# A change to a kernel

A Trainium2 kernel in Tile for eight cores. Each change is traced through the code before it is run; then its result is given, and at the end why.

## The reference

~~~python
import numpy as np
import jax
import jax.numpy as jnp
def _softmax(x, axis=-1):
    return jax.nn.softmax(x, axis=axis)
def _gelu(x):
    return jax.nn.gelu(x, approximate=True)
def _silu(x):
    return jax.nn.silu(x)
def _sigmoid(x):
    return jax.nn.sigmoid(x)
def _layernorm(x, axis=-1, eps=1e-05):
    m = jnp.mean(x, axis=axis, keepdims=True)
    v = jnp.var(x, axis=axis, keepdims=True)
    return (x - m) / jnp.sqrt(v + eps)
def _scatter_add(tgt, idx, src, axis=0):
    return tgt.at[idx].add(src)
def _segment_sum(src, seg, n):
    return jax.ops.segment_sum(src, seg, n)
kernel_name = 'mk_seq_postln_d1_jaxref_r2_bc0283'
def setup_float32(seed: int=0):
    np.random.seed(seed)
    _w = jnp.asarray
    def _L0_attn_setup():
        import jax, jax.numpy as jnp
        import numpy as np
        import math
        HIDDEN = 512
        N_HEADS = 16
        HEAD = HIDDEN // N_HEADS
        key = jax.random.key(0)
        k1, k2, k3 = jax.random.split(key, 3)
        encodings = jax.random.normal(k1, (2, 1024, HIDDEN), dtype=jnp.float32)
        W_attn = jax.random.normal(k2, (HIDDEN, 3 * HIDDEN), dtype=jnp.float32) * 0.02
        b_attn = jnp.zeros((3 * HIDDEN,), dtype=jnp.float32)
        W_out = jax.random.normal(k3, (HIDDEN, HIDDEN), dtype=jnp.float32) * 0.02
        b_out = jnp.zeros((HIDDEN,), dtype=jnp.float32)
        return {'encodings': encodings, 'W_attn': W_attn, 'b_attn': b_attn, 'W_out': W_out, 'b_out': b_out}
    _L0_attn_in = _L0_attn_setup()
    def _L0_ffn_setup():
        import jax, jax.numpy as jnp
        import numpy as np
        CAPACITY_FACTOR = 0.5
        key = jax.random.key(0)
        ks = jax.random.split(key, 5)
        B, S, D, F = (4, 2048, 512, 2048)
        scale_in = 1.0 / np.sqrt(D)
        scale_ff = 1.0 / np.sqrt(F)
        return {'hidden_states': jax.random.normal(ks[0], (B, S, D), dtype=jnp.float32), 'w_router': jax.random.normal(ks[1], (D,), dtype=jnp.float32) * scale_in, 'W1': jax.random.normal(ks[2], (D, F), dtype=jnp.float32) * scale_in, 'b1': jnp.zeros((F,), dtype=jnp.float32), 'W2': jax.random.normal(ks[3], (F, D), dtype=jnp.float32) * scale_ff, 'b2': jnp.zeros((D,), dtype=jnp.float32)}
    _L0_ffn_in = _L0_ffn_setup()
    _d = {'L0_attn_encodings': _L0_attn_in['encodings'], 'L0_attn_W_attn': _L0_attn_in['W_attn'], 'L0_attn_b_attn': _L0_attn_in['b_attn'], 'L0_attn_W_out': _L0_attn_in['W_out'], 'L0_attn_b_out': _L0_attn_in['b_out'], 'L0_ffn_w_router': _L0_ffn_in['w_router'], 'L0_ffn_W1': _L0_ffn_in['W1'], 'L0_ffn_b1': _L0_ffn_in['b1'], 'L0_ffn_W2': _L0_ffn_in['W2'], 'L0_ffn_b2': _L0_ffn_in['b2']}
    _x0 = _d['L0_attn_encodings']
    _d['L0_attn_encodings'] = jax.random.normal(jax.random.fold_in(jax.random.key(0), 1), (8, 1024, 512), dtype=_x0.dtype)
    del _x0
    return _d
def reference_float32(L0_attn_encodings, L0_attn_W_attn, L0_attn_b_attn, L0_attn_W_out, L0_attn_b_out, L0_ffn_w_router, L0_ffn_W1, L0_ffn_b1, L0_ffn_W2, L0_ffn_b2):
    def _L0_attn_ref(encodings, W_attn, b_attn, W_out, b_out):
        import jax, jax.numpy as jnp
        import numpy as np
        import math
        HIDDEN = 512
        N_HEADS = 16
        HEAD = HIDDEN // N_HEADS
        b, n, _ = encodings.shape
        qkv = encodings @ W_attn + b_attn
        q, k, v = jnp.split(qkv, 3, axis=-1)
        def to_heads(t):
            return t.reshape(b, n, N_HEADS, HEAD).transpose(0, 2, 1, 3)
        q, k, v = (to_heads(q), to_heads(k), to_heads(v))
        scores = jnp.einsum('bhki,bhqi->bhkq', k, q) / math.sqrt(HEAD)
        mask = jnp.arange(n)[:, None] <= jnp.arange(n)[None, :]
        scores = jnp.where(mask, scores, jnp.float32(-10000.0))
        attn = jax.nn.softmax(scores, axis=2)
        combined = jnp.einsum('bhkq,bhkl->bhql', attn, v)
        out = combined.transpose(0, 2, 1, 3).reshape(b, n, HIDDEN)
        return out @ W_out + b_out
    def _L0_ffn_ref(hidden_states, w_router, W1, b1, W2, b2):
        import jax, jax.numpy as jnp
        import numpy as np
        CAPACITY_FACTOR = 0.5
        B, S, D = hidden_states.shape
        k = int(S * CAPACITY_FACTOR)
        scores = jnp.einsum('bsd,d->bs', hidden_states, w_router)
        top_scores, top_idx = jax.lax.top_k(scores, k)
        weights = jax.nn.sigmoid(top_scores)
        selected = jnp.take_along_axis(hidden_states, top_idx[:, :, None], axis=1)
        h = jax.nn.gelu(jnp.einsum('bkd,df->bkf', selected, W1) + b1)
        processed = jnp.einsum('bkf,fd->bkd', h, W2) + b2
        update = weights[:, :, None] * processed
        def scatter_one(xb, ib, ub):
            return xb.at[ib].add(ub)
        output = jax.vmap(scatter_one)(hidden_states, top_idx, update)
        return output
    x = L0_attn_encodings
    x = _layernorm(x + _L0_attn_ref(x, L0_attn_W_attn, L0_attn_b_attn, L0_attn_W_out, L0_attn_b_out), axis=-1)
    x = _layernorm(x + _L0_ffn_ref(x, L0_ffn_w_router, L0_ffn_W1, L0_ffn_b1, L0_ffn_W2, L0_ffn_b2), axis=-1)
    return x
_drawn_inputs = setup_float32
def setup_float32(seed=0):
    import zlib
    import numpy as np
    out = dict(_drawn_inputs(seed))
    spreads = {'L0_attn_b_attn': (0.0, 0.1),
     'L0_attn_b_out': (0.0, 0.1),
     'L0_ffn_b1': (0.0, 0.513),
     'L0_ffn_b2': (0.0, 0.358)}
    factors = {'L0_attn_W_attn': 2.955}
    for name, (base, spread) in spreads.items():
        noise = np.random.default_rng([zlib.crc32(name.encode()), seed]).standard_normal(out[name].shape)
        drawn = base * np.exp(spread * noise) if base else spread * noise
        out[name] = jnp.asarray(drawn.astype(out[name].dtype))
    for name, factor in factors.items():
        out[name] = (out[name] * factor).astype(out[name].dtype)
    return out
def setup_inputs():
    return {k: jnp.asarray(v).astype(jnp.bfloat16) for k, v in setup_float32(0).items()}
def reference(**inputs):
    out = reference_float32(**{k: v.astype(jnp.float32) for k, v in inputs.items()})
    return jax.tree.map(lambda v: v.astype(jnp.bfloat16), out)
~~~

## The kernel

This version passes the check below.

~~~python
import math
from collections import deque
from contextlib import ExitStack
from concourse import bass, mybir
from concourse.libnrt import CoreAddress, get_dma_mask_from_physical, logical_to_physical_core_id
BF = mybir.dt.bfloat16
F32 = mybir.dt.float32
F16 = mybir.dt.float16
I32 = mybir.dt.int32
U32 = mybir.dt.uint32
AF = mybir.ActivationFunctionType
ALU = mybir.AluOpType
AX = mybir.AxisListType
ENG = mybir.EngineType
P = 128
B, S, D, F = 8, 1024, 512, 2048
H, HD = 16, 32
KD = D // P
NT = S // P
CW = 256
NCH = S // CW
FT = F // P
KSEL = S // 2
NW = KSEL // P
EPS = 1e-5
WIN = [(0, 128), (128, 256), (256, 384), (384, 1024)]
def input_shard_spec():
    return {"L0_attn_encodings": (("core_a", "core_b", "hbm"), None, None)}
def route(arm):
    r = arm.logical % 8
    root = logical_to_physical_core_id(arm.logical - r, arm.node_id_4)
    to = CoreAddress.from_physical(root)
    return r, dict(pid=to.pnc, routing_id=to.rid,
                   dma_engine_mask=get_dma_mask_from_physical(arm.pa.phys, root))
def arrivals(arm):
    root = logical_to_physical_core_id(arm.logical, arm.node_id_4)
    return sum(get_dma_mask_from_physical(
        logical_to_physical_core_id(arm.logical + r, arm.node_id_4), root).bit_count() for r in range(1, 8))
def kernel(tc, ins, outs):
    nc = tc.nc
    x = ins["L0_attn_encodings"]
    wa, ba = ins["L0_attn_W_attn"], ins["L0_attn_b_attn"]
    wo, bo = ins["L0_attn_W_out"], ins["L0_attn_b_out"]
    wr = ins["L0_ffn_w_router"]
    w1, b1 = ins["L0_ffn_W1"], ins["L0_ffn_b1"]
    w2, b2 = ins["L0_ffn_W2"], ins["L0_ffn_b2"]
    out = outs[0]
    groups = [list(range(8))]
    fin = nc.dram_tensor("fin", [S, D], BF)
    x1d = nc.dram_tensor("x1d", [S, D], BF)
    land = nc.dram_tensor("land", [B, S, D], BF)
    es = ExitStack()
    cst = es.enter_context(tc.sbuf_pool(name="cst", bufs=1))
    wrk = es.enter_context(tc.sbuf_pool(name="wrk", bufs=2))
    psS = es.enter_context(tc.psum_pool(name="psS", bufs=3))
    psA = es.enter_context(tc.psum_pool(name="psA", bufs=1))
    psF = es.enter_context(tc.psum_pool(name="psF", bufs=1))
    es_att = ExitStack()
    att = es_att.enter_context(tc.sbuf_pool(name="att", bufs=1))
    ep = es_att.enter_context(tc.sbuf_pool(name="ep", bufs=10))
    def sc(name, shape, dt):
        return cst.tile(shape, dt, name=name)
    def sa(name, shape, dt):
        return att.tile(shape, dt, name=name)
    xn = sa("xn", [P, NT, D], BF)
    xT = sa("xT", [P, KD, S], BF)
    Wa = sa("Wa", [P, KD, 3 * D], BF)
    Wo = sc("Wo", [P, KD, D], BF)
    W1 = sc("W1", [P, KD, F], BF)
    W2 = sc("W2", [P, FT, D], BF)
    QK = sa("QK", [P, 2, KD, S], BF)
    V = sa("V", [P, NT, H, HD + 1], BF)
    x1b = sc("x1b", [P, NT, D], BF)
    xv = x[0].rearrange("(t p) d -> p t d", p=P)
    wav = wa[:, :].rearrange("(k p) n -> p k n", p=P)
    brow = sc("brow", [28, P], BF)
    nc.gpsimd.dma_start(out=brow[0:12, :], in_=ba[:].rearrange("(r c) -> r c", c=P))
    nc.gpsimd.dma_start(out=brow[12:28, :], in_=b1[:].rearrange("(r c) -> r c", c=P))
    nc.sync.dma_start(out=xn[:, 0:2, :], in_=xv[:, 0:2, :])
    for n0 in (0, D, 2 * D, CW, D + CW, 2 * D + CW):
        nc.sync.dma_start(out=Wa[:, :, n0:n0 + CW], in_=wav[:, :, n0:n0 + CW])
    nc.sync.dma_start(out=xn[:, 2:4, :], in_=xv[:, 2:4, :])
    nc.sync.dma_start(out=xn[:, 4:8, :], in_=xv[:, 4:8, :])
    nc.sync.dma_start(out=Wo[:], in_=wo[:, :].rearrange("(k p) n -> p k n", p=P))
    wrb = sc("wrb", [P, D], BF)
    nc.sync.dma_start(out=wrb[:], in_=wr[:].partition_broadcast(P))
    bob = sc("bob", [P, D], BF)
    nc.sync.dma_start(out=bob[:], in_=bo[:].partition_broadcast(P))
    b2b = sc("b2b", [P, D], BF)
    nc.sync.dma_start(out=b2b[:], in_=b2[:].partition_broadcast(P))
    nc.sync.dma_start(out=W1[:], in_=w1[:, :].rearrange("(k p) n -> p k n", p=P))
    nc.sync.dma_start(out=W2[:], in_=w2[:, :].rearrange("(k p) n -> p k n", p=P))
    idb = sc("idb", [P, P], BF)
    nc.vector.memset(idb[:], 1.0)
    nc.gpsimd.affine_select(out=idb[:], in_=idb[:], pattern=[[1, P]], compare_op=ALU.is_equal,
                            fill=0.0, base=0, channel_multiplier=-1)
    idf = sc("idf", [P, P], F32)
    nc.vector.tensor_copy(idf[:], idb[:])
    tri = sc("tri", [P, P], BF)
    nc.vector.memset(tri[:], 1.0)
    nc.gpsimd.affine_select(out=tri[:], in_=tri[:], pattern=[[1, P]], compare_op=ALU.is_gt,
                            fill=0.0, base=0, channel_multiplier=-1)
    ones = sc("ones", [P, P], BF)
    nc.vector.memset(ones[:], 1.0)
    nc.vector.memset(V[:, :, :, HD:HD + 1], 1.0)
    iof = sa("iof", [P, KSEL], F32)
    nc.gpsimd.iota(iof[:], pattern=[[1, KSEL]], base=0, channel_multiplier=0,
                   allow_small_or_imprecise_dtypes=True)
    ioh = sc("ioh", [P, KSEL], F16)
    nc.vector.tensor_copy(ioh[:], iof[:])
    mhalf = sc("mhalf", [P, 2], F32)
    nc.vector.memset(mhalf[:], -0.5)
    pay = sc("pay", [P, NT, 4], BF)
    pidx = sc("pidx", [P, NT, 2], F32)
    nc.gpsimd.iota(pidx[:, :, 0], pattern=[[1, NT]], base=0, channel_multiplier=0,
                   allow_small_or_imprecise_dtypes=True)
    nc.gpsimd.iota(pidx[:, :, 1], pattern=[[0, NT]], base=0, channel_multiplier=1,
                   allow_small_or_imprecise_dtypes=True)
    nc.vector.tensor_copy(pay[:, :, 0:2], pidx[:])
    wsum = sc("wsum", [P, 1], F32)
    nc.vector.reduce_sum(wsum[:], wrb[:], axis=AX.X)
    bias = sc("bias", [P, D], F32)
    bT = sc("bT", [P, 28], F32)
    bTb = sc("bTb", [P, 28], BF)
    R = sc("R", [P, NT, H], F32)
    s_col = sc("s_col", [P, NT], F32)
    s_row = sc("s_row", [P, S], F32)
    C = sc("C", [P, NT, S], BF)
    def load_xT(t, pool=None, tag="f"):
        pt = (pool or psF).tile([P, KD, P], BF, name="ptx", tag=tag)
        for d in range(KD):
            nc.tensor.transpose(pt[:, d, :], xn[:, t, d * P:(d + 1) * P], idb[:])
        nc.vector.tensor_copy(xT[:, :, t * P:(t + 1) * P], pt[:])
    def qk_mm(ps, g, c0):
        for which in range(2):
            for d in range(KD):
                nc.tensor.matmul(ps[:, which * CW:(which + 1) * CW],
                                 Wa[:, d, which * D + g * P: which * D + (g + 1) * P],
                                 xT[:, d, c0:c0 + CW], start=(d == 0), stop=(d == KD - 1))
    def qk_out(ps, g, c0):
        nc.vector.tensor_tensor(QK[:, :, g, c0:c0 + CW], ps.rearrange("p (w c) -> p w c", w=2),
                                bT[:, g:g + 5:4].unsqueeze(2).to_broadcast([P, 2, CW]), ALU.add)
    def qk(g, j):
        ps = psF.tile([P, 512], F32, name="psqm", tag="f")
        qk_mm(ps[:], g, j * CW)
        qk_out(ps[:], g, j * CW)
    def v_mm(ps, t):
        for d in range(KD):
            nc.tensor.matmul(ps, xT[:, d, t * P:(t + 1) * P], Wa[:, d, 2 * D:3 * D],
                             start=(d == 0), stop=(d == KD - 1))
    def vproj(t):
        ps = psF.tile([P, 512], F32, name="psv", tag="f")
        v_mm(ps[:], t)
        nc.vector.tensor_copy(V[:, t, :, 0:HD], ps[:].rearrange("p (h e) -> p h e", h=H))
    scale = 1.0 / math.sqrt(HD)
    E = {}
    def score_unit(j, g, u):
        c0 = j * CW
        diag = u == j
        st = [psS.tile([P, 2, 512], F32, name=f"ps{a}", tag="s") for a in range(2)]
        for kk in range(2):
            kt = 2 * u + kk
            q0 = P if (diag and kk) else 0
            w = CW - q0
            for h in range(4):
                hs = slice(HD * h, HD * (h + 1))
                nc.tensor.matmul(st[h // 2][:, h % 2, kk * CW: kk * CW + w],
                                 QK[hs, 1, g, kt * P:(kt + 1) * P], QK[hs, 0, g, c0 + q0:c0 + CW],
                                 start=True, stop=True)
        n = 384 if diag else 512
        for a in range(2):
            e = ep.tile([P, 2, 512], BF, name="e", tag="e")
            nc.scalar.activation(e[:, :, 0:n], st[a][:, :, 0:n], AF.Exp, scale=scale)
            if diag:
                m = e[:, :, :].rearrange("p h (b c) -> p h b c", c=CW)[:, :, :, 0:P]
                nc.gpsimd.affine_select(out=m, in_=m, pattern=[[0, 2], [0, 2], [1, P]],
                                        compare_op=ALU.is_ge, fill=0.0, base=0, channel_multiplier=-1)
            E[j, g, u, a] = e
    AV = {}
    def av_unit(j, g, u, first, last):
        if first:
            AV[j, g] = psA.tile([P, 2, 4, HD + 1], F32, name="av", tag="a")
        av = AV[j, g]
        todo = [(kk, qi, h) for kk in range(2) for h in range(4) for qi in range(2)
                if not (u == j and kk == 1 and qi == 0)]
        for i, (kk, qi, h) in enumerate(todo):
            off = CW if (u == j and kk == 1) else kk * CW + qi * P
            nc.tensor.matmul(av[:, qi, h, :], E[j, g, u, h // 2][:, h % 2, off:off + P],
                             V[:, 2 * u + kk, 4 * g + h, :], start=(first and i == 0),
                             stop=(last and i == len(todo) - 1), skip_group_check=True)
        if last:
            rl = R[:, 2 * j:2 * j + 2, 4 * g:4 * g + 4]
            nc.vector.reciprocal(rl, av[:, :, :, HD])
            nc.vector.tensor_tensor(
                on[j][:, :, g * P:(g + 1) * P].rearrange("p q (h e) -> p q h e", h=4), av[:, :, :, 0:HD],
                rl.unsqueeze(3).to_broadcast([P, 2, 4, HD]), ALU.mult)
    on, OT, rs, mv, sr = {}, {}, {}, {}, {}
    def o_transpose(j, g):
        pt = psF.tile([P, 2, P], BF, name="pto", tag="f")
        for qi in range(2):
            nc.tensor.transpose(pt[:, qi, :], on[j][:, qi, g * P:(g + 1) * P], idb[:])
        nc.vector.tensor_copy(OT[j][:, g, :], pt[:].rearrange("p q c -> p (q c)"))
    def out_proj(j, qi):
        if qi == 0:
            mv[j] = wrk.tile([P, 2, 2], F32, name="mv", tag="mv")
            sr[j] = wrk.tile([P, 2], F32, name="sr", tag="sr")
        t = 2 * j + qi
        xr = wrk.tile([P, D], F32, name="xr", tag="xr")
        nc.gpsimd.tensor_tensor(xr[:], xn[:, t, :], bias[:], ALU.add)
        ps = psF.tile([P, 512], F32, name="pso", tag="f")
        for g in range(KD):
            nc.tensor.matmul(ps[:], OT[j][:, g, qi * P:(qi + 1) * P], Wo[:, g, :],
                             start=(g == 0), stop=(g == KD - 1))
        r = wrk.tile([P, D], F32, name="r", tag="r", bufs=4)
        rs[j, qi] = r
        nc.vector.tensor_tensor(r[:], ps[:], xr[:], ALU.add)
        st = wrk.tile([P, 6], F32, name="st", tag="st")
        nc.vector.bn_stats(st[:], r[:])
        nc.vector.bn_aggr(mv[j][:, qi, :], st[:])
        junk = wrk.tile([P, D], F32, name="junk", tag="junk", bufs=1)
        nc.vector.scalar_tensor_tensor(junk[:], r[:], 1.0, wrb[:], ALU.mult, ALU.mult,
                                       accum_out=sr[j][:, qi:qi + 1])
        if qi == 1:
            norm(j)
    finr = fin[:, :].rearrange("(t p) d -> p t d", p=P)
    x1r = x1d[:, :].rearrange("(t p) d -> p t d", p=P)
    def norm(j):
        mean, var = mv[j][:, :, 0], mv[j][:, :, 1]
        t1 = wrk.tile([P, 2], F32, name="t1", tag="t1")
        rstd = wrk.tile([P, 2], F32, name="rstd", tag="rstd")
        nb = wrk.tile([P, 2], F32, name="nb", tag="nb")
        nc.vector.tensor_scalar(t1[:], var, EPS, None, ALU.add)
        nc.gpsimd.tensor_tensor(rstd[:], t1[:], mhalf[:], ALU.pow)
        nc.vector.tensor_scalar(nb[:], mean, wsum[:], None, ALU.mult)
        nc.vector.tensor_tensor(sr[j][:], sr[j][:], nb[:], ALU.subtract)
        nc.vector.tensor_tensor(sr[j][:], sr[j][:], rstd[:], ALU.mult)
        nc.vector.tensor_scalar(s_col[:, 2 * j:2 * j + 2], sr[j][:], 3e38, -3e38, ALU.min, ALU.max)
        for qi in range(2):
            nc.vector.tensor_scalar(x1b[:, 2 * j + qi, :], rs[j, qi][:], mean[:, qi:qi + 1],
                                    rstd[:, qi:qi + 1], ALU.subtract, ALU.mult)
        nc.sync.dma_start(out=x1r[:, 2 * j:2 * j + 2, :], in_=x1b[:, 2 * j:2 * j + 2, :])
        a = wrk.tile([P, 2], F32, name="a", tag="a")
        t2 = wrk.tile([P, 2], F32, name="t2", tag="t2")
        base = wrk.tile([P, 2, D], BF, name="base", tag="base")
        nc.gpsimd.tensor_tensor(t2[:], rstd[:], rstd[:], ALU.mult)
        nc.gpsimd.tensor_tensor(t2[:], t2[:], var, ALU.mult)
        nc.gpsimd.tensor_scalar(t2[:], t2[:], EPS / 4, None, ALU.add)
        nc.gpsimd.tensor_tensor(t2[:], t2[:], mhalf[:], ALU.pow)
        nc.gpsimd.tensor_tensor(a[:], t2[:], rstd[:], ALU.mult)
        nb2 = wrk.tile([P, 2], F32, name="nb2", tag="nb2")
        nc.gpsimd.tensor_tensor(nb2[:], mean, a[:], ALU.mult)
        nc.gpsimd.tensor_scalar(nb2[:], nb2[:], -1.0, None, ALU.mult)
        for qi in range(2):
            nc.gpsimd.tensor_scalar(base[:, qi, :], rs[j, qi][:], a[:, qi:qi + 1], nb2[:, qi:qi + 1],
                                    ALU.mult, ALU.add)
        nc.sync.dma_start(out=finr[:, 2 * j:2 * j + 2, :], in_=base[:])
    def compare(j):
        pr = psF.tile([P, 2, P], F32, name="psr", tag="f")
        for qi in range(2):
            nc.tensor.transpose(pr[:, qi, :], s_col[:, 2 * j + qi:2 * j + qi + 1].to_broadcast([P, P]), idf[:])
        c0 = j * CW
        nc.vector.tensor_copy(s_row[:, c0:c0 + CW], pr[:].rearrange("p q c -> p (q c)"))
        for u in range(2 * j + 2):
            su = s_col[:, u:u + 1]
            if u < 2 * j:
                nc.vector.tensor_scalar(C[:, u, c0:c0 + CW], s_row[:, c0:c0 + CW], su, None, ALU.is_le)
                continue
            if u > 0:
                nc.vector.tensor_scalar(C[:, u, 0:u * P], s_row[:, 0:u * P], su, None, ALU.is_lt)
            dg = s_row[:, u * P:(u + 1) * P]
            dd = C[:, u, u * P:(u + 1) * P]
            nc.vector.scalar_tensor_tensor(dd, dg, su, tri[:], ALU.is_le, ALU.mult)
            nc.vector.scalar_tensor_tensor(dd, dg, su, dd, ALU.is_lt, ALU.max)
            if u == 2 * j:
                nc.vector.tensor_scalar(C[:, u, (u + 1) * P:(u + 2) * P], s_row[:, (u + 1) * P:(u + 2) * P],
                                        su, None, ALU.is_le)
    def setup():
        pb = psF.tile([P, 512], F32, name="psb", tag="f")
        for g in range(KD):
            nc.tensor.matmul(pb[:], bTb[:, 8 + g:9 + g].to_broadcast([P, P]), Wo[:, g, :],
                             start=(g == 0), stop=(g == KD - 1))
        nc.vector.tensor_tensor(bias[:], pb[:], bob[:], ALU.add)
    units = [(j, g, u) for j in range(NCH) for g in range(KD) for u in [j] + list(range(j))]
    with es, tc.manual_schedule(engines={ENG.PE}):
        pt = psF.tile([P, 28], BF, name="ptb", tag="f")
        nc.tensor.transpose(pt[:], brow[:], idb[0:28, 0:28])
        nc.vector.tensor_copy(bT[:], pt[:])
        nc.vector.tensor_copy(bTb[:], pt[:])
        for t in range(2):
            load_xT(t, psA, "a") if t else load_xT(t)
        for gp in range(2):
            ps = psS.tile([P, 2, 512], F32, name="psq", tag="s")
            for b in range(2):
                qk_mm(ps[:, b, :], 2 * gp + b, 0)
            for b in range(2):
                qk_out(ps[:, b, :], 2 * gp + b, 0)
            if gp == 0:
                score_unit(*units[0])
        for t in range(2):
            vproj(t)
        must, extra = deque(), deque()
        for j in range(NCH):
            on[j] = wrk.tile([P, 2, D], BF, name="on", tag="on")
            OT[j] = wrk.tile([P, KD, CW], BF, name="OT", tag="OT")
            n_here = (j + 1) * KD
            if j + 1 < NCH:
                for t in (2 * j + 2, 2 * j + 3):
                    must.append(lambda t=t: load_xT(t))
                for g in range(KD):
                    must.append(lambda g=g, j=j: qk(g, j + 1))
                    if g < 2:
                        must.append(lambda t=2 * j + 2 + g: vproj(t))
            if j == 0:
                must.append(setup)
            for i in range(n_here):
                n = sum((k + 1) * KD for k in range(j)) + i
                if n + 1 < len(units):
                    score_unit(*units[n + 1])
                for _ in range(-(-len(must) // max(1, n_here - 1 - i))):
                    if must:
                        must.popleft()()
                for _ in range(2):
                    if extra and extra[0][0] <= n:
                        extra.popleft()[1]()
                if n >= 1:
                    pj, pg, pu = units[n - 1]
                    last = units[n][:2] != (pj, pg)
                    av_unit(pj, pg, pu, pu == pj, last)
                    if last:
                        extra.append((n + 1, lambda j=pj, g=pg: o_transpose(j, g)))
                        if pg == KD - 1:
                            for qi in range(2):
                                extra.append((n + 2 + qi, lambda j=pj, qi=qi: out_proj(j, qi)))
                            extra.append((n + 6, lambda j=pj: compare(j)))
        av_unit(*units[-1], units[-1][2] == units[-1][0], True)
        while extra:
            extra.popleft()[1]()
        o_transpose(NCH - 1, KD - 1)
        for qi in range(2):
            out_proj(NCH - 1, qi)
        compare(NCH - 1)
        es_att.close()
        gt = sc("gt", [P, NT], F32)
        nc.scalar.activation(gt[:], s_col[:], AF.Tanh, scale=0.5)
        nc.vector.tensor_scalar(gt[:], gt[:], 0.25, 0.25, ALU.mult, ALU.add)
        nc.vector.tensor_copy(pay[:, :, 2], gt[:])
        nc.vector.tensor_tensor(pay[:, :, 3], gt[:], pay[:, :, 2], ALU.subtract)
        rp = psF.tile([P, NT], F32, name="rp", tag="f")
        for i in range(NT):
            for u in range(NT):
                nc.tensor.matmul(rp[:, i:i + 1], C[:, u, i * P:(i + 1) * P], ones[:, 0:1],
                                 start=(u == 0), stop=(u == NT - 1))
        sel = sc("sel", [P, NT], BF)
        nc.vector.tensor_scalar(sel[:], rp[:], float(KSEL), None, ALU.is_lt)
        pp_ = psA.tile([P, NT], F32, name="pp_", tag="a")
        nc.tensor.matmul(pp_[:], tri[:], sel[:], start=True, stop=False)
        for t in range(NT - 1):
            nc.tensor.matmul(pp_[:, t + 1:], ones[:], sel[:, t:t + 1].to_broadcast([P, NT - 1 - t]),
                             start=False, stop=(t == NT - 2))
        place = sc("place", [P, NT], F32)
        nc.vector.scalar_tensor_tensor(place[:], sel[:], -4096.0, pp_[:], ALU.mult, ALU.add)
        nc.vector.tensor_scalar(place[:], place[:], 4096.0, None, ALU.add)
        PM = C[:, :, 0:KSEL]
        ffn = es.enter_context(tc.sbuf_pool(name="ffn", bufs=2))
        def onehot(w):
            for t in range(NT):
                nc.vector.tensor_scalar(PM[:, t, w * P:(w + 1) * P], ioh[:, w * P:(w + 1) * P],
                                        place[:, t:t + 1], None, ALU.is_equal)
        info = {}
        def fetch(w):
            ws = slice(w * P, (w + 1) * P)
            pp = psF.tile([P, 4], F32, name="pp", tag="f")
            for t in range(NT):
                nc.tensor.matmul(pp[:], PM[:, t, ws], pay[:, t, :], start=(t == 0), stop=(t == NT - 1))
            pl = ffn.tile([P, 4], F32, name="pl", tag="pl", bufs=NW)
            nc.vector.tensor_copy(pl[:], pp[:])
            gate = ffn.tile([P, 1], F32, name="gate", tag="gate", bufs=NW)
            nc.vector.tensor_tensor(gate[:], pl[:, 2:3], pl[:, 3:4], ALU.add)
            idx = ffn.tile([P, 1], I32, name="idx", tag="idx", bufs=NW)
            nc.vector.scalar_tensor_tensor(idx[:], pl[:, 0:1], float(P), pl[:, 1:2], ALU.mult, ALU.add)
            xs = ffn.tile([P, D], BF, name="xs", tag="xs", bufs=NW)
            nc.gpsimd.indirect_dma_start(
                out=xs[:], out_offset=None, in_=x1d[:, :],
                in_offset=bass.IndirectOffsetOnAxis(ap=idx[:].bitcast(U32), axis=0))
            info[w] = gate, idx, xs
        def rows_T(w):
            xsT = ffn.tile([P, KD, P], BF, name="xsT", tag="xsT")
            if w == 0:
                pt = psA.tile([P, KD, P], F32, name="ptg", tag="a")
                for d in range(KD):
                    for t in range(NT):
                        nc.tensor.matmul(pt[:, d, :], x1b[:, t, d * P:(d + 1) * P], PM[:, t, 0:P],
                                         start=(t == 0), stop=(t == NT - 1))
            else:
                pt = psF.tile([P, KD, P], BF, name="ptg", tag="f")
                for d in range(KD):
                    nc.tensor.transpose(pt[:, d, :], info[w][2][:, d * P:(d + 1) * P], idb[:])
            nc.vector.tensor_copy(xsT[:], pt[:])
            return xsT
        hT = {}
        def up(w, xsT):
            hT[w] = ffn.tile([P, FT, P], BF, name="hT", tag="hT")
            for f8 in range(2):
                hp = psS.tile([P, 2, 512], F32, name="hp", tag="s")
                for ff in range(8):
                    f = f8 * 8 + ff
                    o = hp[:, ff // 4, (ff % 4) * P:(ff % 4 + 1) * P]
                    for d in range(KD):
                        nc.tensor.matmul(o, W1[:, d, f * P:(f + 1) * P], xsT[:, d, :],
                                         start=(d == 0), stop=(d == KD - 1))
                for ff in range(8):
                    f = f8 * 8 + ff
                    o = hp[:, ff // 4, (ff % 4) * P:(ff % 4 + 1) * P]
                    nc.scalar.activation(hT[w][:, f, :], o, AF.Gelu_apprx_tanh, bias=bT[:, 12 + f:13 + f])
        def down(w):
            gate, idx, xs = info[w]
            xb = ffn.tile([P, D], F32, name="xb", tag="xb")
            nc.vector.scalar_tensor_tensor(xb[:], b2b[:], gate[:], xs[:], ALU.mult, ALU.add)
            yp = psA.tile([P, 512], F32, name="yp", tag="a")
            for f in range(FT):
                nc.tensor.matmul(yp[:], hT[w][:, f, :], W2[:, f, :], start=(f == 0), stop=(f == FT - 1))
            u_ = ffn.tile([P, D], F32, name="u_", tag="u_")
            nc.vector.scalar_tensor_tensor(u_[:], yp[:], gate[:], xb[:], ALU.mult, ALU.add)
            st = ffn.tile([P, 6], F32, name="st2", tag="st")
            mv2 = ffn.tile([P, 2], F32, name="mv2", tag="mv2")
            nc.vector.bn_stats(st[:], u_[:])
            nc.vector.bn_aggr(mv2[:], st[:])
            t1 = ffn.tile([P, 1], F32, name="t12", tag="t12")
            nc.vector.tensor_scalar(t1[:], mv2[:, 1:2], EPS / 4, None, ALU.add)
            nc.gpsimd.tensor_tensor(t1[:], t1[:], mhalf[:, 0:1], ALU.pow)
            yb = ffn.tile([P, D], BF, name="yb", tag="yb")
            nc.vector.tensor_scalar(yb[:], u_[:], mv2[:, 0:1], t1[:], ALU.subtract, ALU.mult)
            nc.gpsimd.indirect_dma_start(
                out=fin[:, :], out_offset=bass.IndirectOffsetOnAxis(ap=idx[:].bitcast(U32), axis=0),
                in_=yb[:], in_offset=None)
            a, b = WIN[w]
            for arm in tc.SwitchCoreId([ENG.Pool, ENG.SP], n=128):
                r, to = route(arm)
                if r:
                    cc.remote_dma(land[r, a:b, :], fin[a:b, :], remote_sem=cc.sems[w], **to)
                    continue
                nc.sync.dma_start(out=out[0, a:b, :], in_=fin[a:b, :])
                if w == 0:
                    cc.wait_entry_barrier(synchronizes=[land[:, :, :]])
                cc.wait_inc(cc.sems[w], arrivals(arm), acquire=[land[:, :, :]])
                nc.sync.dma_start(out=out[1:, a:b, :], in_=land[1:, a:b, :])
        with tc.collective(replica_groups=groups, shared_outs=[land[:, :, :]], sems=NW) as cc:
            onehot(0)
            xT0 = rows_T(0)
            fetch(0)
            for w in range(1, NW):
                onehot(w)
                fetch(w)
            up(0, xT0)
            for w in range(1, NW):
                up(w, rows_T(w))
                down(w - 1)
            down(NW - 1)
~~~

## The check

Each version is built for the chip and then run in the instruction-level simulator with its race detector on. The run must end, and the outputs must be finite and agree with the reference within bounds. A version can fail by a data race, a semaphore race, a deadlock, NaN or inf, wrong values, a read of memory that it has not written, or a refusal by the build. The simulator fills memory that was never written with NaN and refuses most reads of bytes that still belong to an earlier tile. Tile gives a tile its slot at its first write; tiles of one tag take their slots in the order in which the code first writes them, while other ready work may be reordered; a deadlock over slots is found when the kernel is built.

## Change 1, to the kernel above

~~~diff
--- before.py
+++ after.py
@@ -73,12 +73,19 @@
     x1b = sc("x1b", [P, NT, D], BF)
     xv = x[0].rearrange("(t p) d -> p t d", p=P)
     wav = wa[:, :].rearrange("(k p) n -> p k n", p=P)
-    brow = sc("brow", [28, P], BF)
-    nc.gpsimd.dma_start(out=brow[0:12, :], in_=ba[:].rearrange("(r c) -> r c", c=P))
-    nc.gpsimd.dma_start(out=brow[12:28, :], in_=b1[:].rearrange("(r c) -> r c", c=P))
+    brow = sc("brow", [32, P], BF)
+    warm = sc("warm", [P, 512], BF)
+    nc.vector.memset(warm[:], 0.0)
+    def load_wa(n0):
+        nc.sync.dma_start(out=Wa[:, :, n0:n0 + CW], in_=wav[:, :, n0:n0 + CW])
     nc.sync.dma_start(out=xn[:, 0:2, :], in_=xv[:, 0:2, :])
-    for n0 in (0, D, 2 * D, CW, D + CW, 2 * D + CW):
-        nc.sync.dma_start(out=Wa[:, :, n0:n0 + CW], in_=wav[:, :, n0:n0 + CW])
+    load_wa(0)
+    load_wa(D)
+    nc.scalar.dma_start(out=brow[0:12, :], in_=ba[:].rearrange("(r c) -> r c", c=P))
+    nc.scalar.dma_start(out=brow[12:28, :], in_=b1[:].rearrange("(r c) -> r c", c=P))
+    nc.scalar.dma_start(out=brow[28:32, :], in_=wr[:].rearrange("(r c) -> r c", c=P))
+    for n0 in (CW, D + CW, 2 * D, 2 * D + CW):
+        load_wa(n0)
     nc.sync.dma_start(out=xn[:, 2:4, :], in_=xv[:, 2:4, :])
     nc.sync.dma_start(out=xn[:, 4:8, :], in_=xv[:, 4:8, :])
     nc.sync.dma_start(out=Wo[:], in_=wo[:, :].rearrange("(k p) n -> p k n", p=P))
@@ -107,7 +114,7 @@
     nc.gpsimd.iota(iof[:], pattern=[[1, KSEL]], base=0, channel_multiplier=0,
                    allow_small_or_imprecise_dtypes=True)
     ioh = sc("ioh", [P, KSEL], F16)
-    nc.vector.tensor_copy(ioh[:], iof[:])
+    nc.vector.tensor_scalar(ioh[:], iof[:], -1024.0, None, ALU.add)
     mhalf = sc("mhalf", [P, 2], F32)
     nc.vector.memset(mhalf[:], -0.5)
     pay = sc("pay", [P, NT, 4], BF)
@@ -117,20 +124,31 @@
     nc.gpsimd.iota(pidx[:, :, 1], pattern=[[0, NT]], base=0, channel_multiplier=1,
                    allow_small_or_imprecise_dtypes=True)
     nc.vector.tensor_copy(pay[:, :, 0:2], pidx[:])
-    wsum = sc("wsum", [P, 1], F32)
-    nc.vector.reduce_sum(wsum[:], wrb[:], axis=AX.X)
+    nwsum = sc("nwsum", [P, 1], F32)
+    cb = sc("cb", [P, 1], F32)
+    wow = sc("wow", [P, KD], F32)
+    wow3 = sc("wow3", [P, KD, 3], BF)
     bias = sc("bias", [P, D], F32)
-    bT = sc("bT", [P, 28], F32)
-    bTb = sc("bTb", [P, 28], BF)
+    bT = sc("bT", [P, 32], F32)
+    bTb = sc("bTb", [P, 32], BF)
     R = sc("R", [P, NT, H], F32)
     s_col = sc("s_col", [P, NT], F32)
     s_row = sc("s_row", [P, S], F32)
-    C = sc("C", [P, NT, S], BF)
-    def load_xT(t, pool=None, tag="f"):
-        pt = (pool or psF).tile([P, KD, P], BF, name="ptx", tag=tag)
-        for d in range(KD):
-            nc.tensor.transpose(pt[:, d, :], xn[:, t, d * P:(d + 1) * P], idb[:])
-        nc.vector.tensor_copy(xT[:, :, t * P:(t + 1) * P], pt[:])
+    C = sc("C", [P, NT, CW], BF)
+    cnt = sc("cnt", [P, NT], F32)
+    rank = sc("rank", [P, NT], F32)
+    PM = sc("PM", [P, NT, KSEL], BF)
+    def load_xT(t, n, eng):
+        pt = psS.tile([P, n, KD, P], BF, name="ptx", tag="s")
+        for i in range(n):
+            for d in range(KD):
+                nc.tensor.transpose(pt[:, i, d, :], xn[:, t + i, d * P:(d + 1) * P], idb[:])
+        for i in range(n):
+            dst = xT[:, :, (t + i) * P:(t + i + 1) * P]
+            if eng[i]:
+                nc.scalar.copy(dst, pt[:, i])
+            else:
+                nc.vector.tensor_copy(dst, pt[:, i])
     def qk_mm(ps, g, c0):
         for which in range(2):
             for d in range(KD):
@@ -152,6 +170,18 @@
         ps = psF.tile([P, 512], F32, name="psv", tag="f")
         v_mm(ps[:], t)
         nc.vector.tensor_copy(V[:, t, :, 0:HD], ps[:].rearrange("p (h e) -> p h e", h=H))
+    def qk2(gp, j):
+        ps = psS.tile([P, 2, 512], F32, name="psq", tag="s")
+        for b in range(2):
+            qk_mm(ps[:, b, :], 2 * gp + b, j * CW)
+        for b in range(2):
+            qk_out(ps[:, b, :], 2 * gp + b, j * CW)
+    def v2(t):
+        ps = psS.tile([P, 2, 512], F32, name="psv2", tag="s")
+        for b in range(2):
+            v_mm(ps[:, b, :], t + b)
+        nc.scalar.copy(V[:, t, :, 0:HD], ps[:, 0, :].rearrange("p (h e) -> p h e", h=H))
+        nc.vector.tensor_copy(V[:, t + 1, :, 0:HD], ps[:, 1, :].rearrange("p (h e) -> p h e", h=H))
     scale = 1.0 / math.sqrt(HD)
     E = {}
     def score_unit(j, g, u):
@@ -195,33 +225,41 @@
                 on[j][:, :, g * P:(g + 1) * P].rearrange("p q (h e) -> p q h e", h=4), av[:, :, :, 0:HD],
                 rl.unsqueeze(3).to_broadcast([P, 2, 4, HD]), ALU.mult)
     on, OT, rs, mv, sr = {}, {}, {}, {}, {}
-    def o_transpose(j, g):
-        pt = psF.tile([P, 2, P], BF, name="pto", tag="f")
-        for qi in range(2):
-            nc.tensor.transpose(pt[:, qi, :], on[j][:, qi, g * P:(g + 1) * P], idb[:])
-        nc.vector.tensor_copy(OT[j][:, g, :], pt[:].rearrange("p q c -> p (q c)"))
-    def out_proj(j, qi):
+    def o_transpose(j):
+        pt = psF.tile([P, KD, 2, P], BF, name="pto", tag="f")
+        for g in range(KD):
+            for qi in range(2):
+                nc.tensor.transpose(pt[:, g, qi, :], on[j][:, qi, g * P:(g + 1) * P], idb[:])
+        nc.vector.tensor_copy(OT[j][:].rearrange("p g c -> p (g c)"), pt[:].rearrange("p g q c -> p (g q c)"))
+    def out_proj(j, qi, ps=None):
         if qi == 0:
             mv[j] = wrk.tile([P, 2, 2], F32, name="mv", tag="mv")
-            sr[j] = wrk.tile([P, 2], F32, name="sr", tag="sr")
         t = 2 * j + qi
+        if ps is None:
+            ps = psF.tile([P, 512], F32, name="pso", tag="f")[:]
         xr = wrk.tile([P, D], F32, name="xr", tag="xr")
         nc.gpsimd.tensor_tensor(xr[:], xn[:, t, :], bias[:], ALU.add)
-        ps = psF.tile([P, 512], F32, name="pso", tag="f")
         for g in range(KD):
-            nc.tensor.matmul(ps[:], OT[j][:, g, qi * P:(qi + 1) * P], Wo[:, g, :],
+            nc.tensor.matmul(ps, OT[j][:, g, qi * P:(qi + 1) * P], Wo[:, g, :],
                              start=(g == 0), stop=(g == KD - 1))
         r = wrk.tile([P, D], F32, name="r", tag="r", bufs=4)
         rs[j, qi] = r
-        nc.vector.tensor_tensor(r[:], ps[:], xr[:], ALU.add)
+        nc.vector.tensor_tensor(r[:], ps, xr[:], ALU.add)
         st = wrk.tile([P, 6], F32, name="st", tag="st")
         nc.vector.bn_stats(st[:], r[:])
         nc.vector.bn_aggr(mv[j][:, qi, :], st[:])
-        junk = wrk.tile([P, D], F32, name="junk", tag="junk", bufs=1)
-        nc.vector.scalar_tensor_tensor(junk[:], r[:], 1.0, wrb[:], ALU.mult, ALU.mult,
-                                       accum_out=sr[j][:, qi:qi + 1])
-        if qi == 1:
-            norm(j)
+    def raw_scores(j):
+        ps = psF.tile([P, 2, 4], F32, name="pss", tag="f")
+        for qi in range(2):
+            t = 2 * j + qi
+            for g in range(KD):
+                nc.tensor.matmul(ps[:, qi, 0:3], OT[j][:, g, qi * P:(qi + 1) * P], wow3[:, g, :],
+                                 start=(g == 0), stop=(g == KD - 1))
+            for d in range(KD):
+                nc.tensor.matmul(ps[:, qi, 3:4], xT[:, d, t * P:(t + 1) * P], bTb[:, 28 + d:29 + d],
+                                 start=(d == 0), stop=(d == KD - 1))
+        sr[j] = wrk.tile([P, 2], F32, name="sr", tag="sr")
+        nc.vector.reduce_sum(sr[j][:], ps[:], axis=AX.X)
     finr = fin[:, :].rearrange("(t p) d -> p t d", p=P)
     x1r = x1d[:, :].rearrange("(t p) d -> p t d", p=P)
     def norm(j):
@@ -231,10 +269,8 @@
         nb = wrk.tile([P, 2], F32, name="nb", tag="nb")
         nc.vector.tensor_scalar(t1[:], var, EPS, None, ALU.add)
         nc.gpsimd.tensor_tensor(rstd[:], t1[:], mhalf[:], ALU.pow)
-        nc.vector.tensor_scalar(nb[:], mean, wsum[:], None, ALU.mult)
-        nc.vector.tensor_tensor(sr[j][:], sr[j][:], nb[:], ALU.subtract)
-        nc.vector.tensor_tensor(sr[j][:], sr[j][:], rstd[:], ALU.mult)
-        nc.vector.tensor_scalar(s_col[:, 2 * j:2 * j + 2], sr[j][:], 3e38, -3e38, ALU.min, ALU.max)
+        nc.vector.scalar_tensor_tensor(nb[:], mean, nwsum[:], sr[j][:], ALU.mult, ALU.add)
+        nc.vector.scalar_tensor_tensor(s_col[:, 2 * j:2 * j + 2], nb[:], cb[:], rstd[:], ALU.add, ALU.mult)
         for qi in range(2):
             nc.vector.tensor_scalar(x1b[:, 2 * j + qi, :], rs[j, qi][:], mean[:, qi:qi + 1],
                                     rstd[:, qi:qi + 1], ALU.subtract, ALU.mult)
@@ -258,114 +294,126 @@
         pr = psF.tile([P, 2, P], F32, name="psr", tag="f")
         for qi in range(2):
             nc.tensor.transpose(pr[:, qi, :], s_col[:, 2 * j + qi:2 * j + qi + 1].to_broadcast([P, P]), idf[:])
-        c0 = j * CW
-        nc.vector.tensor_copy(s_row[:, c0:c0 + CW], pr[:].rearrange("p q c -> p (q c)"))
-        for u in range(2 * j + 2):
-            su = s_col[:, u:u + 1]
-            if u < 2 * j:
-                nc.vector.tensor_scalar(C[:, u, c0:c0 + CW], s_row[:, c0:c0 + CW], su, None, ALU.is_le)
-                continue
-            if u > 0:
-                nc.vector.tensor_scalar(C[:, u, 0:u * P], s_row[:, 0:u * P], su, None, ALU.is_lt)
-            dg = s_row[:, u * P:(u + 1) * P]
-            dd = C[:, u, u * P:(u + 1) * P]
-            nc.vector.scalar_tensor_tensor(dd, dg, su, tri[:], ALU.is_le, ALU.mult)
-            nc.vector.scalar_tensor_tensor(dd, dg, su, dd, ALU.is_lt, ALU.max)
-            if u == 2 * j:
-                nc.vector.tensor_scalar(C[:, u, (u + 1) * P:(u + 2) * P], s_row[:, (u + 1) * P:(u + 2) * P],
-                                        su, None, ALU.is_le)
+        prf = pr[:].rearrange("p q c -> p (q c)")
+        a, b = 2 * j, 2 * j + 1
+        nc.vector.tensor_scalar(C[:, a, P:], pr[:, 1, :], s_col[:, a:a + 1], None, ALU.is_le, ALU.add,
+                                accum_out=cnt[:, a:a + 1])
+        for i, u in enumerate((a, b)):
+            dd = C[:, u, i * P:(i + 1) * P]
+            nc.vector.scalar_tensor_tensor(dd, pr[:, i, :], s_col[:, u:u + 1], tri[:], ALU.is_le, ALU.mult)
+            nc.vector.scalar_tensor_tensor(dd, pr[:, i, :], s_col[:, u:u + 1], dd, ALU.is_lt, ALU.max)
+        for u in range(2 * j):
+            nc.vector.tensor_scalar(C[:, u, :], prf, s_col[:, u:u + 1], None, ALU.is_le, ALU.add,
+                                    accum_out=cnt[:, u:u + 1])
+    def ranks(j):
+        a, b = 2 * j, 2 * j + 1
+        rp = psF.tile([P, 2], F32, name="rp", tag="f")
+        for i in range(2):
+            us = [a + k for k in range(i + 1)] + list(range(a))
+            for n, u in enumerate(us):
+                nc.tensor.matmul(rp[:, i:i + 1], C[:, u, i * P:(i + 1) * P], ones[:, 0:1],
+                                 start=(n == 0), stop=(n == len(us) - 1))
+        if a:
+            nc.vector.scalar_tensor_tensor(rank[:, 0:a], rank[:, 0:a], float(2 * P), cnt[:, 0:a],
+                                           ALU.add, ALU.subtract)
+        nc.vector.scalar_tensor_tensor(rank[:, a:b], rp[:, 0:1], float(P), cnt[:, a:b], ALU.add, ALU.subtract)
+        nc.vector.tensor_copy(rank[:, b:b + 1], rp[:, 1:2])
     def setup():
         pb = psF.tile([P, 512], F32, name="psb", tag="f")
         for g in range(KD):
             nc.tensor.matmul(pb[:], bTb[:, 8 + g:9 + g].to_broadcast([P, P]), Wo[:, g, :],
                              start=(g == 0), stop=(g == KD - 1))
         nc.vector.tensor_tensor(bias[:], pb[:], bob[:], ALU.add)
+        nc.vector.reduce_sum(nwsum[:], wrb[:], axis=AX.X)
+        nc.vector.tensor_scalar(nwsum[:], nwsum[:], -1.0, None, ALU.mult)
+        junk = wrk.tile([P, D], F32, name="junk", tag="junk", bufs=1)
+        nc.vector.scalar_tensor_tensor(junk[:], bias[:], 1.0, wrb[:], ALU.mult, ALU.mult, accum_out=cb[:])
+        for g in range(KD):
+            nc.vector.scalar_tensor_tensor(junk[:], Wo[:, g, :], 1.0, wrb[:], ALU.mult, ALU.mult,
+                                           accum_out=wow[:, g:g + 1])
+        for i in range(3):
+            nc.vector.tensor_copy(wow3[:, :, i], wow[:])
+            if i < 2:
+                nc.vector.tensor_tensor(wow[:], wow[:], wow3[:, :, i], ALU.subtract)
     units = [(j, g, u) for j in range(NCH) for g in range(KD) for u in [j] + list(range(j))]
     with es, tc.manual_schedule(engines={ENG.PE}):
-        pt = psF.tile([P, 28], BF, name="ptb", tag="f")
-        nc.tensor.transpose(pt[:], brow[:], idb[0:28, 0:28])
+        wp = psF.tile([P, 512], F32, name="wp", tag="f")
+        for _ in range(8):
+            nc.tensor.matmul(wp[:], warm[:, 0:P], warm[:], start=True, stop=True)
+        load_xT(0, 2, (0, 1))
+        pt = psA.tile([P, 32], BF, name="ptb", tag="a")
+        nc.tensor.transpose(pt[:], brow[:], idb[0:32, 0:32])
         nc.vector.tensor_copy(bT[:], pt[:])
         nc.vector.tensor_copy(bTb[:], pt[:])
-        for t in range(2):
-            load_xT(t, psA, "a") if t else load_xT(t)
-        for gp in range(2):
-            ps = psS.tile([P, 2, 512], F32, name="psq", tag="s")
-            for b in range(2):
-                qk_mm(ps[:, b, :], 2 * gp + b, 0)
-            for b in range(2):
-                qk_out(ps[:, b, :], 2 * gp + b, 0)
-            if gp == 0:
-                score_unit(*units[0])
-        for t in range(2):
-            vproj(t)
-        must, extra = deque(), deque()
         for j in range(NCH):
-            on[j] = wrk.tile([P, 2, D], BF, name="on", tag="on")
-            OT[j] = wrk.tile([P, KD, CW], BF, name="OT", tag="OT")
-            n_here = (j + 1) * KD
-            if j + 1 < NCH:
-                for t in (2 * j + 2, 2 * j + 3):
-                    must.append(lambda t=t: load_xT(t))
-                for g in range(KD):
-                    must.append(lambda g=g, j=j: qk(g, j + 1))
-                    if g < 2:
-                        must.append(lambda t=2 * j + 2 + g: vproj(t))
-            if j == 0:
-                must.append(setup)
-            for i in range(n_here):
-                n = sum((k + 1) * KD for k in range(j)) + i
-                if n + 1 < len(units):
-                    score_unit(*units[n + 1])
-                for _ in range(-(-len(must) // max(1, n_here - 1 - i))):
-                    if must:
-                        must.popleft()()
-                for _ in range(2):
-                    if extra and extra[0][0] <= n:
-                        extra.popleft()[1]()
-                if n >= 1:
-                    pj, pg, pu = units[n - 1]
-                    last = units[n][:2] != (pj, pg)
-                    av_unit(pj, pg, pu, pu == pj, last)
-                    if last:
-                        extra.append((n + 1, lambda j=pj, g=pg: o_transpose(j, g)))
-                        if pg == KD - 1:
-                            for qi in range(2):
-                                extra.append((n + 2 + qi, lambda j=pj, qi=qi: out_proj(j, qi)))
-                            extra.append((n + 6, lambda j=pj: compare(j)))
+            on[j] = wrk.tile([P, 2, D], BF, name="on", tag="on", bufs=4)
+            OT[j] = wrk.tile([P, KD, CW], BF, name="OT", tag="OT", bufs=4)
+        qk2(0, 0)
+        qk2(1, 0)
+        score_unit(*units[0])
+        v2(0)
+        score_unit(*units[1])
+        load_xT(2, 2, (0, 1))
+        av_unit(0, 0, 0, True, True)
+        score_unit(*units[2])
+        qk2(0, 1)
+        av_unit(0, 1, 0, True, True)
+        score_unit(*units[3])
+        qk2(1, 1)
+        av_unit(0, 2, 0, True, True)
+        load_xT(4, 4, (0, 1, 0, 1))
+        fill = {1: [setup, lambda: o_transpose(0)], 2: [], 3: []}
+        for j in (2, 3):
+            for g in range(KD):
+                fill[j - 1].append(lambda g=g, j=j: qk(g, j))
+            for t in (2 * j, 2 * j + 1):
+                fill[j - 1].append(lambda t=t: vproj(t))
+        def post(j):
+            return [lambda: out_proj(j, 0), lambda: out_proj(j, 1), lambda: raw_scores(j), lambda: norm(j),
+                    lambda: None, lambda: compare(j), lambda: ranks(j)]
+        fill[2] += [lambda: o_transpose(1)] + post(0)
+        fill[3] += [lambda: o_transpose(2)] + post(1) + post(2)
+        v2(2)
+        for n in range(3, len(units)):
+            j, g, u = units[n]
+            if n + 1 < len(units):
+                score_unit(*units[n + 1])
+            if j:
+                left = len([1 for k in units[n:] if k[0] == j])
+                for _ in range(-(-len(fill[j]) // left)):
+                    if fill[j]:
+                        fill[j].pop(0)()
+            pj, pg, pu = units[n - 1]
+            if n > 3:
+                av_unit(pj, pg, pu, pu == pj, units[n][:2] != (pj, pg))
         av_unit(*units[-1], units[-1][2] == units[-1][0], True)
-        while extra:
-            extra.popleft()[1]()
-        o_transpose(NCH - 1, KD - 1)
+        o_transpose(NCH - 1)
+        pso = psS.tile([P, 2, 512], F32, name="pso3", tag="s")
+        raw_scores(NCH - 1)
         for qi in range(2):
-            out_proj(NCH - 1, qi)
+            out_proj(NCH - 1, qi, pso[:, qi, :])
+        norm(NCH - 1)
         compare(NCH - 1)
+        ranks(NCH - 1)
         es_att.close()
         gt = sc("gt", [P, NT], F32)
         nc.scalar.activation(gt[:], s_col[:], AF.Tanh, scale=0.5)
         nc.vector.tensor_scalar(gt[:], gt[:], 0.25, 0.25, ALU.mult, ALU.add)
         nc.vector.tensor_copy(pay[:, :, 2], gt[:])
         nc.vector.tensor_tensor(pay[:, :, 3], gt[:], pay[:, :, 2], ALU.subtract)
-        rp = psF.tile([P, NT], F32, name="rp", tag="f")
-        for i in range(NT):
-            for u in range(NT):
-                nc.tensor.matmul(rp[:, i:i + 1], C[:, u, i * P:(i + 1) * P], ones[:, 0:1],
-                                 start=(u == 0), stop=(u == NT - 1))
         sel = sc("sel", [P, NT], BF)
-        nc.vector.tensor_scalar(sel[:], rp[:], float(KSEL), None, ALU.is_lt)
+        nc.vector.tensor_scalar(sel[:], rank[:], float(KSEL), None, ALU.is_lt)
         pp_ = psA.tile([P, NT], F32, name="pp_", tag="a")
         nc.tensor.matmul(pp_[:], tri[:], sel[:], start=True, stop=False)
         for t in range(NT - 1):
             nc.tensor.matmul(pp_[:, t + 1:], ones[:], sel[:, t:t + 1].to_broadcast([P, NT - 1 - t]),
                              start=False, stop=(t == NT - 2))
-        place = sc("place", [P, NT], F32)
-        nc.vector.scalar_tensor_tensor(place[:], sel[:], -4096.0, pp_[:], ALU.mult, ALU.add)
-        nc.vector.tensor_scalar(place[:], place[:], 4096.0, None, ALU.add)
-        PM = C[:, :, 0:KSEL]
+        place = sc("place", [P, NT], F16)
+        nc.vector.scalar_tensor_tensor(place[:], sel[:], -1024.0, pp_[:], ALU.mult, ALU.add)
         ffn = es.enter_context(tc.sbuf_pool(name="ffn", bufs=2))
-        def onehot(w):
-            for t in range(NT):
-                nc.vector.tensor_scalar(PM[:, t, w * P:(w + 1) * P], ioh[:, w * P:(w + 1) * P],
-                                        place[:, t:t + 1], None, ALU.is_equal)
+        def onehot(a, b):
+            nc.vector.tensor_tensor(PM[:, :, a:b], ioh[:, a:b].unsqueeze(1).to_broadcast([P, NT, b - a]),
+                                    place[:].unsqueeze(2).to_broadcast([P, NT, b - a]), ALU.is_equal)
         info = {}
         def fetch(w):
             ws = slice(w * P, (w + 1) * P)
@@ -445,11 +493,11 @@
                 cc.wait_inc(cc.sems[w], arrivals(arm), acquire=[land[:, :, :]])
                 nc.sync.dma_start(out=out[1:, a:b, :], in_=land[1:, a:b, :])
         with tc.collective(replica_groups=groups, shared_outs=[land[:, :, :]], sems=NW) as cc:
-            onehot(0)
+            onehot(0, P)
             xT0 = rows_T(0)
             fetch(0)
+            onehot(P, KSEL)
             for w in range(1, NW):
-                onehot(w)
                 fetch(w)
             up(0, xT0)
             for w in range(1, NW):
~~~

### Trace

1. The diff by hunk.
   - Loads: `brow` grows to 32 rows (rows 28..31 hold `wr`), its DMAs move to the scalar queue, `warm` is new and `Wa` loads are reordered.
   - `ioh` becomes iota-1024 in F16.
   - `wsum` gives way to `nwsum`, `cb`, `wow`, `wow3`. `C` shrinks to [P,NT,CW]. `cnt`, `rank` and a separate `PM` are new. `load_xT` takes n tiles on tag "s".
   - `qk2` and `v2` are new, on psS.
   - `o_transpose` does all g at once, `out_proj` takes an optional `ps`, and `raw_scores` is new.
   - `norm`, `compare`, `ranks` and `setup` carry new score arithmetic.
   - The schedule is rewritten, and `on`/`OT` have bufs=4.
   - `place` becomes F16 and `onehot` is one `tensor_tensor`.

2. PSUM space. psS has 3 slots of [P,2,512] F32, 4 KiB each, so 6 banks; psA and psF take one each; total 8. `ptx` with n=4 is 4·4·128·2 = 4096 bytes, fitting the "s" slot. `pto` is 4·2·128·2 = 2048 bytes, one bank. Each transpose output of 256 bytes stays inside a bank. Closed.

3. SBUF space, per partition.
   - cst: Wo 4096, W1 16384, W2 16384, x1b 8192, brow 256, warm 1024, wrb/bob/b2b 3072, idb 256, idf 512, tri 256, ones 256, ioh 1024, bias 2048, s_row 4096, C 8·256·2 = 4096, PM 8·512·2 = 8192, small ones about 1 KiB: about 71 KiB. C was 16384 before, so cst barely changes.
   - wrk: on 4·2048, OT 4·2048, xr 4096, r 8192, junk 2048, base 4096, about 35 KiB.
   - att: xn 8192, xT 8192, Wa 12288, QK 16384, V 8·16·33·2 = 8448, iof 2048, about 54 KiB; ep 10·2048 = 20 KiB.
   - The sum is near 180 KiB, under about 208 KiB usable. Closed.

4. Does every part of `brow` have a writer before the transpose? Rows 0:12, 12:28 and 28:32 are each loaded; `ba` is 1536 = 12·128, `b1` 2048 = 16·128, `wr` 512 = 4·128. DMA start partitions are free. The transpose uses `idb[0:32, 0:32]`, output [P,32]. `bTb[:, 28+d]` for d<4 is `wr` in chunks, matching `xT[:, d]`. Closed.

5. Warm-up matmuls: `warm` is memset; `wp` is written and never read. Its psF slot is released after its writes, and the next "f" tile is `qk`, `setup` or `o_transpose`. Closed.

6. psS ordering. Order of first writes: ptx, psq, psq, ps0/ps1 (unit 0), psv2, ps0/ps1 (unit 1), ptx, and so on. Each tile is read by ScalarE or VectorE soon after, with no dependence on later PE work: `E` slots are the only exception. `ep` has 10 and a unit takes 2. Before av(0) units 0 and 1 are scored (4 tiles); in the loop at n, `score_unit(n+1)` precedes `av_unit(n-1)`, so units n-1, n, n+1 hold 6. At n=3, av(2) has already been issued, since `av_unit(0, 2, 0, True, True)` precedes and `if n > 3` skips it. At n=4, av(3) runs. Closed.

7. psA: `ptb`, then `av`, single slot. `ptb` is read by two vector copies. `av(0,0)` finishes first and last in one call; for j≥1 one group is open at a time. `last` compares units[n][:2] with the previous pair. Closed.

8. Do V and QK exist before reads? Unit 0..3 need QK for j=0: `qk2(0,0)`, `qk2(1,0)` cover g 0..3. av(0,*) needs V 0,1: `v2(0)`. At n=3, score_unit(4) is (1,0,1), needing QK columns 256..511 from `qk2(0,1)`, `qk2(1,1)`. V 2,3 come from `v2(2)` before the loop. av(0,3,0) runs at n=4. For j=1, 8 units (n=4..11). fill[1] has setup, o_transpose(0), 4 qk, 2 vproj = 8 items, one per trip.

9. Does o_transpose(0) come after av of unit 3? At n=4, the fill pops `setup`, then av(3) runs. At n=5, `o_transpose(0)` is popped, after `on[0]` is complete. QK for j=2: popped at n=6..9, vproj at 10, 11; score_unit(12) = (2,0,2) is issued at n=11 before the fill, needing g=0 only, done at n=6. V 4,5 by n=11; the av for unit 12 is at n=13. xT 4..7 from `load_xT(4, 4, …)`. Closed.

10. fill[2]: 4 qk(j=3), 2 vproj, o_transpose(1), then 7 for post(0) = 14 over 12 units (n=12..23). Counts: ceil(14/12)=2, then 12/11→2, 10/10→1, onward 1. So n=12 pops 2 qk, n=13 pops 2 qk, n=14,15 vproj, n=16 o_transpose(1). The av of unit 11 ran at n=12. Closed. fill[3]: o_transpose(2), 14 posts, 15 over 16 units: n=24 pops o_transpose(2) before av_unit(units[23]). Units[23] is (2,3,1), the last of group (2,3), whose `on[2]` columns 384..511 are written only in that `av_unit`.

11. Is that pop at n=24 really taken? `left` at n=24 counts units from 24 with j=3: 16. ceil(15/16) = 1, so o_transpose(2) pops at n=24, and av_unit(2,3,1,…,last=True) follows it in code. Recheck the unit numbering: j=0 has 4 units (0..3), j=1 has 8 (4..11), j=2 has 12 (12..23), j=3 has 16 (24..39). Correct. The transpose of g=3 therefore reads `on[2][:, qi, 384:512]` ahead of its write in program order. Does the order list in step 10 for o_transpose(1) avoid it? It does, at n=16. o_transpose(0) at n=5 does too. Only j=2 is early.

12. What does the early read meet? `on` has bufs=4 and four tiles, so `on[2]` has its own slot, never used by an earlier tile. The tile's first three 128-column groups are written; the last 128 columns of both qi rows are not. Dependencies are tracked from the order of tracing, so the transpose gets no wait on the later write; the late write becomes a write after read. PE order is manual and keeps the transpose first. The bytes are unwritten, which the simulator fills with NaN.

13. Remaining places. `raw_scores` reduces 4 values: three bf16 parts of Wo·wr plus x·wr; `cb` covers bias·wr. `junk` is reused in sequence. C in `compare(j)` is overwritten only after `ranks(j-1)` in order. `cnt[:, a]` is written from columns P:; `cnt[:, b]` is written in later compares before it is read by `rank[:, 0:a]`. Ranks: within diagonal units the count is by matmul, elsewhere by 128 or 256 minus count. `place` for selected rows is position-1024, exact in F16; unselected rows are at 0 or more, never matching. Closed.

14. Weighing. Every other new access has a writer in time. The read of `on[2]` columns 384..511 at n=24 is certain on every schedule and precedes any output. The forecast is a stop for an uninitialised read; NaN in the results would be the alternative appearance of the same fault.

Verdict before the run: it reads memory that it has not written, or goes out of bounds (chance of passing: 4 in 100).

### Result

The version produced NaN or inf.

~~~text
concourse.bass_interp.WorkerFailure: Worker process crashed during simulation: 1 (exit code 1), 2 (exit code 1), 3 (exit code 1), 4 (exit code 1), 5 (exit code 1), 6 (exit code 1), 7 (exit code 1), 8 (exit code 1)
Worker 1 raised bass_rust.NonfiniteError: pto_1317 has 32768 nan elements, 25%
(The other workers' errors are in this exception's `raised`, and on stderr.)
~~~

## Trying a fix

Steps 10 to 12 already found this fault. The message fits them: `pto` is [P, KD, 2, P], 131072 elements, and 32768 of them, 25%, are one of four `g` groups. That is `g` = 3 of `o_transpose(2)`, popped at `n` = 24 before `av_unit` of `units[23]`.

~~~diff
--- before.py
+++ after.py
@@ -373,5 +373,5 @@
                     lambda: None, lambda: compare(j), lambda: ranks(j)]
         fill[2] += [lambda: o_transpose(1)] + post(0)
-        fill[3] += [lambda: o_transpose(2)] + post(1) + post(2)
+        fill[3] += post(1) + [lambda: o_transpose(2)] + post(2)
         v2(2)
         for n in range(3, len(units)):
~~~

The list keeps 15 items over 16 units. `post(1)` runs at n = 24 to 30 on `OT[1]`, ready since n = 16; `o_transpose(2)` moves to n = 31, after the last `av_unit` of j = 2 at n = 24; `post(2)` fills 32 to 38. Ranks stay in order and no slot count changes. The main risk is a fault after this point that the NaN hid, such as a selection changed by the new score arithmetic. Chance of passing: 87 in 100.

The patched version passed the check.

The run confirms that the one-line move cures the fault: `o_transpose(2)` now pops at n=31, after the last write of `on[2]`, and the kernel passes in the simulator (the patched version was not run on a chip). The patch writes no wait itself, and the new score arithmetic stays. The transposes come seven trips later, behind `post(1)`; since they are now traced after the write of `on[2]`, Tile orders them after it. Placing `av_unit` ahead of the fill loop would also mend it, but reorders every trip that has both.

## Why change 1 failed

The rule comes from the code and from how accesses are tracked: PE order is manual, and a read traced ahead of its write gets no wait on it. Before the change, `extra.append((n + 1, lambda j=pj, g=pg: o_transpose(j, g)))` stood after the last `av_unit` of its group, so no transpose could be queued too early.

On a chip (not run) the printed code shows harm: the transposes of `g` = 3 would precede the `av_unit` of `units[23]`, which writes those columns, so leftover bytes would enter `OT[2]` and the output projection.

The trace in hindsight. Steps 10 to 12 decided it, by counting the trip at which `o_transpose(2)` pops.

One sentence of step 13 is false, the one on ranks: `us = [a + k for k in range(i + 1)] + list(range(a))` puts the earlier units into the matmul too, so 128 or 256 minus the count serves only the later columns. The slip touches neither an access nor the cause. The unit ranges 4..11, 12..23 and 24..39, the pop at n=16 for `o_transpose(1)`, the 15 items over 16 units, and the PSUM sizes all recount.

Step 14 and the verdict forecast an uninitialised-read stop, with NaN only as the alternative; the run reported NaN, so the fault was right and its forecast form was not. The trace named no second fault, and the patched version's pass shows none in the simulator.

To carry over. When work is moved into per-unit filler queues, compute the trip at which each item pops and compare it with the trip that issues the last write of the tile it reads, especially where the filler runs before the lagging unit in the same trip.
